# Pacing of the Pool queue's indirect DMAs: the row scatter into the slot scratch and the row gather from the y scratch

A Trainium2 kernel in raw Bass, reviewed for correctness before it was run.

## The reference

~~~python
import numpy as np
import jax
import jax.numpy as jnp
def _softmax(x, axis=-1):
    return jax.nn.softmax(x, axis=axis)
def _gelu(x):
    return jax.nn.gelu(x, approximate=True)
def _silu(x):
    return jax.nn.silu(x)
def _sigmoid(x):
    return jax.nn.sigmoid(x)
def _layernorm(x, axis=-1, eps=1e-05):
    m = jnp.mean(x, axis=axis, keepdims=True)
    v = jnp.var(x, axis=axis, keepdims=True)
    return (x - m) / jnp.sqrt(v + eps)
def _scatter_add(tgt, idx, src, axis=0):
    return tgt.at[idx].add(src)
def _segment_sum(src, seg, n):
    return jax.ops.segment_sum(src, seg, n)
kernel_name = 'mk_macaron_d1_jaxref_r8_ae8249'
def setup_inputs(seed: int=0):
    np.random.seed(seed)
    _w = jnp.asarray
    def _L0_attn_setup():
        import jax, jax.numpy as jnp
        import numpy as np
        B, L, H, U = (4, 512, 128, 128)
        key = jax.random.key(seed)
        k0, k1, k2, k3 = jax.random.split(key, 4)
        inputs = jax.random.normal(k0, (B, L, H), dtype=jnp.float32)
        W_rkv = jax.random.normal(k1, (H, 3 * U), dtype=jnp.float32) / np.sqrt(H)
        b_rkv = jnp.zeros((3 * U,), dtype=jnp.float32)
        W_o = jax.random.normal(k2, (U, H), dtype=jnp.float32) / np.sqrt(U)
        b_o = jnp.zeros((H,), dtype=jnp.float32)
        r_min, r_max = (0.9, 0.999)
        u = jax.random.uniform(k3, (U,), dtype=jnp.float32)
        nu_log = jnp.log(-0.5 * jnp.log(u * (r_max ** 2 - r_min ** 2) + r_min ** 2))
        gamma_log = jnp.zeros((U,), dtype=jnp.float32)
        return {'inputs': inputs, 'W_rkv': W_rkv, 'b_rkv': b_rkv, 'W_o': W_o, 'b_o': b_o, 'nu_log': nu_log, 'gamma_log': gamma_log}
    _L0_attn_in = _L0_attn_setup()
    def _L0_ffn_setup():
        import jax, jax.numpy as jnp
        import numpy as np
        EPS = 1e-06
        N_EXPERTS = 8
        def _rms_norm(x, scale, eps=EPS):
            mean_sq = jnp.mean(x.astype(jnp.float32) ** 2, axis=-1, keepdims=True)
            s = scale.astype(jnp.float32) * jax.lax.rsqrt(mean_sq + eps)
            return x * s.astype(x.dtype)
        def _dist2(x, y):
            nx = jnp.sum(x ** 2, axis=-1)[..., :, None]
            ny = jnp.sum(y ** 2, axis=-1)[..., None, :]
            return nx + ny - 2.0 * (x @ y.T)
        key = jax.random.key(seed)
        ks = jax.random.split(key, 5)
        dim, hidden, E = (128, 256, N_EXPERTS)
        x = jax.random.normal(ks[0], (4, 256, dim), dtype=jnp.float32)
        scale = jnp.ones((dim,), dtype=jnp.float32)
        centroids = jax.random.normal(ks[1], (E, dim), dtype=jnp.float32)
        up_w = jax.random.normal(ks[2], (E, dim, hidden * 2), dtype=jnp.float32) * dim ** (-0.5)
        down_w = jax.random.normal(ks[3], (E, hidden, dim), dtype=jnp.float32) * hidden ** (-0.5)
        return {'x': x, 'scale': scale, 'centroids': centroids, 'up_w': up_w, 'down_w': down_w}
    _L0_ffn_in = _L0_ffn_setup()
    _d = {'L0_attn_inputs': _L0_attn_in['inputs'], 'L0_attn_W_rkv': _L0_attn_in['W_rkv'], 'L0_attn_b_rkv': _L0_attn_in['b_rkv'], 'L0_attn_W_o': _L0_attn_in['W_o'], 'L0_attn_b_o': _L0_attn_in['b_o'], 'L0_attn_nu_log': _L0_attn_in['nu_log'], 'L0_attn_gamma_log': _L0_attn_in['gamma_log'], 'L0_ffn_scale': _L0_ffn_in['scale'], 'L0_ffn_centroids': _L0_ffn_in['centroids'], 'L0_ffn_up_w': _L0_ffn_in['up_w'], 'L0_ffn_down_w': _L0_ffn_in['down_w']}
    _x0 = _d['L0_attn_inputs']
    _d['L0_attn_inputs'] = jax.random.normal(jax.random.fold_in(jax.random.key(seed), 1), (8, 512, 128), dtype=_x0.dtype)
    del _x0
    return _d
def reference(L0_attn_inputs, L0_attn_W_rkv, L0_attn_b_rkv, L0_attn_W_o, L0_attn_b_o, L0_attn_nu_log, L0_attn_gamma_log, L0_ffn_scale, L0_ffn_centroids, L0_ffn_up_w, L0_ffn_down_w):
    def _L0_attn_ref(inputs, W_rkv, b_rkv, W_o, b_o, nu_log, gamma_log):
        import jax, jax.numpy as jnp
        import numpy as np
        B, L, H, U = (4, 512, 128, 128)
        rkv = jnp.einsum('blh,hu->blu', inputs, W_rkv) + b_rkv
        r, k, v = jnp.split(rkv, 3, axis=-1)
        r = jax.nn.sigmoid(r)
        k = jnp.exp(k)
        kv = k * v
        u = jnp.concatenate([kv, k], axis=-1)
        nu = jnp.exp(jnp.concatenate([nu_log, nu_log]))
        gamma = jnp.exp(nu_log + gamma_log) - 1.0
        lam = jnp.exp(-nu)
        a = jnp.broadcast_to(lam, u.shape)
        def combine(c1, c2):
            a1, x1 = c1
            a2, x2 = c2
            return (a1 * a2, x1 * a2 + x2)
        _, y = jax.lax.associative_scan(combine, (a, u), axis=1)
        u1, u2 = jnp.split(y, 2, axis=-1)
        x = (u1 + gamma * kv) / (u2 + gamma * k + 1e-06) * r
        return jnp.einsum('blu,uh->blh', x, W_o) + b_o
    def _L0_ffn_ref(x, scale, centroids, up_w, down_w):
        import jax, jax.numpy as jnp
        import numpy as np
        EPS = 1e-06
        N_EXPERTS = 8
        def _rms_norm(x, scale, eps=EPS):
            mean_sq = jnp.mean(x.astype(jnp.float32) ** 2, axis=-1, keepdims=True)
            s = scale.astype(jnp.float32) * jax.lax.rsqrt(mean_sq + eps)
            return x * s.astype(x.dtype)
        def _dist2(x, y):
            nx = jnp.sum(x ** 2, axis=-1)[..., :, None]
            ny = jnp.sum(y ** 2, axis=-1)[..., None, :]
            return nx + ny - 2.0 * (x @ y.T)
        skip = x
        xn = _rms_norm(x, scale)
        ids = jnp.argmin(_dist2(xn, centroids), axis=-1)
        out = jnp.zeros_like(x)
        for e in range(N_EXPERTS):
            h = jnp.einsum('bsd,dh->bsh', xn, up_w[e])
            a, g = jnp.split(h, 2, axis=-1)
            y = jnp.einsum('bsh,hd->bsd', a * jax.nn.silu(g), down_w[e])
            out = jnp.where((ids == e)[..., None], y, out)
        return out + skip
    x = L0_attn_inputs
    x = x + 0.5 * _L0_ffn_ref(_layernorm(x, axis=-1), L0_ffn_scale, L0_ffn_centroids, L0_ffn_up_w, L0_ffn_down_w)
    x = x + _L0_attn_ref(_layernorm(x, axis=-1), L0_attn_W_rkv, L0_attn_b_rkv, L0_attn_W_o, L0_attn_b_o, L0_attn_nu_log, L0_attn_gamma_log)
    x = x + 0.5 * _L0_ffn_ref(_layernorm(x, axis=-1), L0_ffn_scale, L0_ffn_centroids, L0_ffn_up_w, L0_ffn_down_w)
    return x
_drawn_inputs = setup_inputs
def setup_inputs(seed=0):
    import zlib
    import numpy as np
    out = dict(_drawn_inputs(seed))
    spreads = {'L0_attn_b_rkv': (0.0, 0.1),
     'L0_attn_b_o': (0.0, 0.1),
     'L0_attn_gamma_log': (0.0, 2.0),
     'L0_ffn_scale': (1.0, 0.2)}
    factors = {}
    for name, (base, spread) in spreads.items():
        noise = np.random.default_rng([zlib.crc32(name.encode()), seed]).standard_normal(out[name].shape)
        drawn = base * np.exp(spread * noise) if base else spread * noise
        out[name] = jnp.asarray(drawn.astype(out[name].dtype))
    for name, factor in factors.items():
        out[name] = (out[name] * factor).astype(out[name].dtype)
    return out
~~~

## The kernel before

This version passed the check below.

Parts that the change does not touch are left out, as marked.

~~~python
import concourse.bass as bass
import numpy as np
from concourse import mybir
from contextlib import ExitStack
F32 = mybir.dt.float32
F32R = mybir.dt.float32r
BF16 = mybir.dt.bfloat16
I32 = mybir.dt.int32
U8 = mybir.dt.uint8
ALU = mybir.AluOpType
ACT = mybir.ActivationFunctionType
AX = mybir.AxisListType
P = 128
B, L, D = 8, 512, 128
E, HID = 8, 256
TOKENS = B * L
TILES = TOKENS // P
BT = L // P
SLOT_TILES = TILES + E - 1
FFNS = 2
LN_EPS, RMS_EPS, DEN_EPS = 1e-5, 1e-6, 1e-6
LARGEST = 3.0e38
ROUND = 1.5 * 2.0 ** 23
GATHER_BUFS = 6
X1_GROUPS = ((0, 1), (1, 2), (2, 3), (3, 4), (4, 6), (6, 8))
SEED_AT = (0, 1, 2, 3, 5)
XT_BUFS = 3
HT_BUFS = 4
DOWN_LAG = 4
HID_BUFS = 3
OUT_GROUP = 3
OUT_RING = 4
OUT_BUFS = OUT_RING * OUT_GROUP
OUT_GROUPS = SLOT_TILES // OUT_GROUP
X_GROUPS = 4
X_TILES = TILES // X_GROUPS
ROW_GROUPS = 2
ROW_TILES = TILES // ROW_GROUPS
ROW_BATCHES = B // ROW_GROUPS
ROW_W = 144
ALPHA, BETA, TOKEN = D, D + 1, D + 2
XN_W = TOKEN
X1_W = D + 6
GROUPS2 = ((0, 2), (2, 4), (4, 6), (6, 8))
LOAD_TILES = 3
LOADS = SLOT_TILES // LOAD_TILES
REGION = TILES + 1
EMPTY = E * REGION
ROW_BYTES = 4 * ROW_W
TILE_BYTES = P * ROW_BYTES
def sure(batches):
    return -(-max(0, batches * L - E * (P - 1)) // P)
FIRST_LIST = sure(GROUPS2[2][1])
# ... lines 54 to 62 left out
def macaron(nc, x_in, w_rkv, b_rkv, w_o, b_o, nu_log, gamma_log, ffn_scale, centroids, up_w, down_w, out):
    xn_dram = nc.dram_tensor("xn_scratch", (TOKENS, XN_W), F32, kind="Internal").ap()
    slot_dram = nc.dram_tensor("slot_scratch", ((EMPTY + 1) * P, ROW_W), F32, kind="Internal").ap()
    y_dram = nc.dram_tensor("y_scratch", (SLOT_TILES * P, X1_W), F32, kind="Internal").ap()
# ... lines 67 to 72 left out
    with ExitStack() as ctx:
        def sb(name, shape, dt=F32):
            return ctx.enter_context(nc.sbuf_tensor(name, shape, dt))
        def pb(name):
            return ctx.enter_context(nc.psum_tensor(name, [P, 512], F32))
        def sem(name):
            return ctx.enter_context(nc.semaphore(name))
# ... lines 80 to 126 left out
        iota_j = sb("iota_j", [P, 1])
        n_groups = len(GROUPS2)
        n_levels = n_groups + 1
        n_segs = n_levels * E
# ... lines 131 to 207 left out
        score_ps = [[y_ps[0]] * 2 + [up_ps[0]] * 2 + [up_ps[1]] * 2 + [ht_ps[0], ht_ps[1]], [y_ps[0]] * B]
        rank2_ps = [(y_ps[0] if g < 3 else ht_ps[0])[:, TILES * E:2 * TILES * E] for g in range(len(GROUPS2))]
        count2_ps = [a[:, TILES * E // 2:TILES * E // 2 + E] for a in rank2_ps]
        r_ps, k_ps, v_ps, att_ps, den_ps, num_ps = up_ps[0], up_ps[1], ht_ps[0], ht_ps[1], tr[1], y_ps[1]
        x_loaded = [sem(f"x_loaded{b}") for b in range(B)]
        cent_loaded = sem("cent_loaded")
        cols_loaded = sem("cols_loaded")
        attw_loaded = sem("attw_loaded")
        up_loaded = sem("up_loaded")
        down_loaded = sem("down_loaded")
        const_made = sem("const_made")
        cent_made = sem("cent_made")
        cent_squared = sem("cent_squared")
        cent_scaled = sem("cent_scaled")
        pe_setup = sem("pe_setup")
        act_setup = sem("act_setup")
        dve_setup = sem("dve_setup")
        down_ready = sem("down_ready")
        dve_step = sem("dve_step")
        act_step = sem("act_step")
        args_ready = sem("args_ready")
        seed_ready = sem("seed_ready")
        rows_ready = sem("rows_ready")
        x1_args_ready = sem("x1_args_ready")
        x1_seeded = sem("x1_seeded")
        x1_rows_ready = sem("x1_rows_ready")
        x2_measured = sem("x2_measured")
        x2_args_ready = sem("x2_args_ready")
        x2_seeded = sem("x2_seeded")
        x2_rows_ready = sem("x2_rows_ready")
        xn_act_ready = sem("xn_act_ready")
        xn_pool_ready = sem("xn_pool_ready")
        xn_stored = sem("xn_stored")
        xn_transposed = sem("xn_transposed")
        xn_t_ready = sem("xn_t_ready")
        scored = sem("scored")
        onehot_ready = sem("onehot_ready")
        ranks_ready = sem("ranks_ready")
        in_slot_ready = sem("in_slot_ready")
        src_summed = sem("src_summed")
        route_ready = sem("route_ready")
        experts_ready = sem("experts_ready")
        lo_ready = sem("lo_ready")
        in_tile_ready = sem("in_tile_ready")
        tok_part_ready = sem("tok_part_ready")
        tile_gathered = [sem(f"tile_gathered{i}") for i in range(GATHER_BUFS)]
        rows_filled = sem("rows_filled")
        tokens_filled = sem("tokens_filled")
        prefilled = sem("prefilled")
        scattered = [sem(f"scattered{g}") for g in range(len(GROUPS2))]
        listed = sem("listed")
        padded = sem("padded")
        slots_loaded = [sem(f"slots_loaded{i}") for i in range(LOADS)]
        ab_ready = sem("ab_ready")
        ranks2_ready = sem("ranks2_ready")
        ranks2_read = sem("ranks2_read")
        onehot2_ready = sem("onehot2_ready")
        pos2_ready = sem("pos2_ready")
        base2_ready = sem("base2_ready")
        xt_transposed = sem("xt_transposed")
        xt_ready = sem("xt_ready")
        up_done = sem("up_done")
        silu_ready = sem("silu_ready")
        hid_ready = sem("hid_ready")
        ht_transposed = sem("ht_transposed")
        ht_ready = sem("ht_ready")
        down_done = sem("down_done")
        y_ready = sem("y_ready")
        y_measured = sem("y_measured")
        y_stored = [sem(f"y_stored{i}") for i in range(OUT_RING)]
        y_gathered = [sem(f"y_gathered{b}") for b in range(B)]
        xa_ready = sem("xa_ready")
        xa_transposed = sem("xa_transposed")
        xa_t_ready = sem("xa_t_ready")
        k_done = sem("k_done")
        r_done = sem("r_done")
        v_done = sem("v_done")
        ex_k_ready = sem("ex_k_ready")
        rk_read = sem("rk_read")
        ex_ready = sem("ex_ready")
        kv_ready = sem("kv_ready")
        u_k_ready = sem("u_k_ready")
        u_kv_ready = sem("u_kv_ready")
        den_done = sem("den_done")
        num_done = sem("num_done")
        den_ready = sem("den_ready")
        recip_ready = sem("recip_ready")
        quot_ready = sem("quot_ready")
        gate_ready = sem("gate_ready")
        att_done = sem("att_done")
        x2_ready = sem("x2_ready")
        out_stored = sem("out_stored")
        def xn_written(engine, f, b):
            if f == 0:
                engine.wait_ge(xn_act_ready, b + 1)
                engine.wait_ge(xn_pool_ready, b + 1)
            else:
                engine.wait_ge(xn_act_ready, B + b + 1)
        def tile_here(engine, f, j):
            if f:
                engine.wait_ge(slots_loaded[j // LOAD_TILES], 16 * LOAD_TILES)
            else:
                engine.wait_ge(tile_gathered[j % GATHER_BUFS], 16 * (j // GATHER_BUFS + 1))
        block = ctx.enter_context(nc.Block(no_gpsimd_drain=True))
        @block.sync
        def _(sp):
            for b in range(B):
                sp.dma_start(x[:, BT * b:BT * (b + 1), :], x_tiles[:, BT * b:BT * (b + 1), :]).then_inc(x_loaded[b], 16)
                if b == 0:
                    sp.dma_start(cent[:, :], centroids).then_inc(cent_loaded, 16)
                    sp.dma_start(scale_c, ffn_scale.rearrange("(p a) -> p a", a=1)).then_inc(cent_loaded, 16)
            for src, dst in ((nu_log, nu_c), (gamma_log, gam_c), (b_rkv[0:P], br_c), (b_rkv[P:2 * P], bk_c),
                             (b_rkv[2 * P:3 * P], bv_c)):
                sp.dma_start(dst, src.rearrange("(p a) -> p a", a=1)).then_inc(cols_loaded, 16)
            sp.dma_start(up_sb[:, :].rearrange("p (e h) -> p e h", e=E), up_w.rearrange("e d h -> d e h")).then_inc(up_loaded, 16)
            sp.dma_start(down_raw[:, :, :, :], down_w.rearrange("e (c p) d -> p e c d", p=P)).then_inc(down_loaded, 16)
            sp.dma_start(wrkv[:, :], w_rkv).then_inc(attw_loaded, 16)
            sp.dma_start(wo[:, :], w_o).then_inc(attw_loaded, 16)
            for t in range(BT):
                sp.dma_start(bo_row[:, t * D:(t + 1) * D], b_o.rearrange("(a d) -> a d", a=1)).then_inc(attw_loaded, 16)
            for b in range(B):
                xn_written(sp, 0, b)
                sp.wait_ge(ab_ready, 2 * (b // ROW_BATCHES + 1))
                here = slice(BT * b, BT * (b + 1))
                sp.dma_start(xn_tiles[:, here, :], rows_out[:, here, 0:XN_W]).then_inc(xn_stored, 16)
            sp.wait_ge(rows_filled, 1)
            sp.dma_start(slot_tiles[:, EMPTY, :], empty_row[:, :]).then_inc(prefilled, 16)
            for g in range(OUT_GROUPS):
                sp.wait_ge(y_measured, OUT_GROUP * (g + 1))
                s = OUT_GROUP * (g % OUT_RING)
                sp.dma_start(y_tiles[:, OUT_GROUP * g:OUT_GROUP * (g + 1), :],
                             y_out[:, s:s + OUT_GROUP, :]).then_inc(y_stored[g % OUT_RING], 16)
            def pad_tiles():
                sp.wait_ge(listed, 2)
                for e in range(E):
                    first = nc.values_load(pad_row[0:1, e:e + 1], engines=(mybir.EngineType.SP,), min_val=0,
                                           max_val=(EMPTY - 1) * TILE_BYTES,
                                           skip_runtime_bounds_check_because="a row in or just behind the tiles of an expert")
                    sp.dma_start(slot_bytes[bass.ds(first, TILE_BYTES)].rearrange("(p w) -> p w", p=P),
                                 empty_row[:, :].bitcast(U8)).then_inc(padded, 16)
            def load_tile(k):
                late = int(k >= FIRST_LIST)
                for g, (b0, b1) in enumerate(GROUPS2):
                    if k == (sure(b0) if g else 0):
                        sp.wait_ge(scattered[g], 16 * BT * (b1 - b0))
                if k == sure(B):
                    sp.wait_ge(padded, 16 * E)
                    sp.wait_ge(prefilled, 16)
                over, had = (min(B, ((n * ROW_W - 1) // (BT * X1_W) + 1) if n else 0) for n in (k + 1, k))
                if over > had:
                    xn_written(sp, 1, over - 1)
                    sp.wait_ge(xn_transposed, B + over)
                first = nc.values_load(tile_id[k:k + 1, late:late + 1], engines=(mybir.EngineType.SP,), min_val=0,
                                       max_val=EMPTY * TILE_BYTES, skip_runtime_bounds_check_because="cut at the empty tile")
                sp.dma_start(slot_rows2[:, k, :].bitcast(U8),
                             slot_bytes[bass.ds(first, TILE_BYTES)].rearrange("(p w) -> p w", p=P)
                             ).then_inc(slots_loaded[k // LOAD_TILES], 16)
            sp.wait_ge(listed, 1)
            for k in range(SLOT_TILES):
                if k == FIRST_LIST:
                    pad_tiles()
                load_tile(k)
            sp.wait_ge(out_stored, 16 * SLOT_TILES)
        @block.gpsimd
        def _(pool):
            step = Counter(pool, const_made)
            step.mark(pool.memset(ident[:, :], 0.0))
            step.mark(pool.memset(ones_b[:, :], 1.0))
            step.mark(pool.memset(ones_f[:, :], 1.0))
            step.mark(pool.memset(not_before[:, :], -1.0))
            made = step.mark(pool.memset(within[:, :, :], 1.0))
            step.after(made)
            step.mark(pool.affine_select(out=ident[:, :], in_=ident[:, :], compare_op=ALU.not_equal, fill=1.0,
                                         base=0, pattern=[[-1, P]], channel_multiplier=1))
            step.mark(pool.affine_select(out=not_before[:, :], in_=not_before[:, :], compare_op=ALU.is_ge, fill=0.0,
                                         base=0, pattern=[[-1, P]], channel_multiplier=1))
            step.mark(pool.memset(within[:, :, 0:1], 0.0))
            low = dict(allow_small_or_imprecise_dtypes=True)
            step.mark(pool.iota(iota_slot[:, :, :], [[1, P], [0, X_TILES]], base=0, channel_multiplier=0, **low))
            step.mark(pool.iota(iota_tile[:, :, :], [[1, SLOT_TILES], [0, TILES]], base=0, channel_multiplier=0, **low))
            step.mark(pool.iota(iota_part[:, :], [[0, 1]], base=1, channel_multiplier=1, **low))
            step.mark(pool.iota(iota_tok_tile[:, :], [[P, TILES]], base=0, channel_multiplier=0, **low))
            step.mark(pool.iota(rank_code[:, :, :], [[-1, E], [0, TILES]], base=E, channel_multiplier=0, **low))
            step.mark(pool.iota(iota_j[:, :], [[0, 1]], base=0, channel_multiplier=1, **low))
            step.mark(pool.iota(offset[:, 0, :], [[REGION * P, E]], base=0, channel_multiplier=0, **low))
            step.after(step.mark(pool.memset(empty_row[:, :], 0.0)))
            last_token = pool.to_reg(TOKENS - 1)
            pool.memset(empty_row[:, TOKEN:TOKEN + 1].bitcast(I32), TOKENS).then_inc(rows_filled, 1)
            for b in range(B):
                g, i0 = b // ROW_BATCHES, BT * (b % ROW_BATCHES)
                pool.wait_ge(rows_ready, g + 1)
                r = first_rows[g]
                for i in range(2, BT):
                    last = pool.tensor_scalar(rows_out[:, BT * b + i, 0:D], x[:, BT * b + i, :], r["val"][:, 1, i0 + i:i0 + i + 1],
                                              r["bias"][:, 1, i0 + i:i0 + i + 1], ALU.mult, ALU.add)
                last.then_inc(xn_pool_ready, 1)
            def gather_x(j):
                pool.indirect_dma_start(gathered[:, j % GATHER_BUFS, :], None, xn_dram,
                                        bass.IndirectOffsetOnAxis(ap=src_tok[:, j:j + 1], axis=0)
                                        ).then_inc(tile_gathered[j % GATHER_BUFS], 16)
            def scatter_rows(b):
                g = [b0 <= b < b1 for b0, b1 in GROUPS2].index(True)
                pool.wait_ge(pos2_ready, g + 1)
                xn_written(pool, 1, b)
                pool.wait_ge(ab_ready, 2 * (ROW_GROUPS + g + 1))
                for t in range(BT * b, BT * (b + 1)):
                    pool.indirect_dma_start(slot_dram, bass.IndirectOffsetOnAxis(ap=pos2[:, t:t + 1], axis=0),
                                            rows_out[:, t, :], None).then_inc(scattered[g], 16)
            def gather_y(t):
                pool.indirect_dma_start(x1[:, t, :], None, y_dram,
                                        bass.IndirectOffsetOnAxis(ap=pos_i[:, t:t + 1], axis=0)
                                        ).then_inc(y_gathered[t // BT], 16)
            def scatter_out(j):
                pool.wait_ge(y_ready, SLOT_TILES + j + 1)
                token = slot_rows2[:, j, TOKEN:TOKEN + 1].bitcast(I32)
                pool.indirect_dma_start(out_rows, bass.IndirectOffsetOnAxis(ap=token, axis=0),
                                        out_buf(1, j), None, bounds_check=last_token,
                                        oob_is_err=False).then_inc(out_stored, 16)
            pool.wait_ge(route_ready, 1)
            pool.wait_ge(xn_stored, 16 * B)
            for j in range(SLOT_TILES):
                if j >= GATHER_BUFS:
                    pool.wait_ge(xt_transposed, j - GATHER_BUFS + 1)
                    pool.wait_ge(base2_ready, j - GATHER_BUFS + 1)
                gather_x(j)
            pool.memset(rows_out[:, :, TOKEN + 1:ROW_W], 0.0).then_inc(tokens_filled, 1)
            pool.iota(rows_out[:, :, TOKEN:TOKEN + 1].bitcast(I32), [[P, TILES]], base=0, channel_multiplier=1).then_inc(tokens_filled, 1)
            for s in range(OUT_RING):
                pool.wait_ge(y_stored[s], 16 * sum(1 for g in range(OUT_GROUPS) if g % OUT_RING == s))
            def gather_tiles(t0, t1):
                for t in range(t0, t1):
                    gather_y(t)
            gather_tiles(0, 3 * BT)
            pool.wait_ge(k_done, 1)
            gather_tiles(3 * BT, 4 * BT)
            for b in range(4, B):
                pool.wait_ge(u_k_ready, b - 3)
                gather_tiles(b * BT, (b + 1) * BT)
            pool.wait_ge(tokens_filled, 2)
            for b in range(GROUPS2[-2][0]):
                scatter_rows(b)
            for b in range(GROUPS2[-2][0], B):
                scatter_rows(b)
            for j in range(SLOT_TILES):
                tile_here(pool, 1, j)
                scatter_out(j)
        @block.scalar
        def _(act):
            step = Counter(act, act_step)
            act.preload_act_table_set("natural_log_exp_and_others")
            def columns():
                act.wait_ge(cols_loaded, 16 * 5)
                a = step.mark(nc.scalar.activation(col_tmp[:, 0:1], nu_c, ACT.Exp))
                nc.scalar.activation(col_tmp[:, 1:2], nu_c, ACT.Exp, bias=gam_c).then_inc(act_setup, 1)
                step.after(a)
                nc.scalar.activation(lam[:, :], col_tmp[:, 0:1], ACT.Exp, scale=-1.0).then_inc(act_setup, 1)
                nc.scalar.mul(neg_br[:, :], br_c, -1.0).then_inc(act_setup, 1)
            def transposed_copy(f, b):
                n = B * f + b
                act.wait_ge(xn_transposed, n + 1)
                if n >= 2:
                    act.wait_ge(scored, n - 1)
                nc.scalar.copy(xn_t[:, n % 2, :], (tr[0] if f else tr[n % 2])[:, :]).then_inc(xn_t_ready, 1)
            def base_rows(f, j):
                tile_here(act, f, j)
                if f:
                    g = min(len(GROUPS2) - 1, ((j + 1) * D - 1) // (BT * ROW_W) // 2)
                    act.wait_ge(scattered[g], 16 * BT * (GROUPS2[g][1] - GROUPS2[g][0]))
                elif j >= OUT_BUFS:
                    g = j // OUT_GROUP
                    act.wait_ge(y_stored[g % OUT_RING], 16 * (g // OUT_RING))
                row = slot_rows(f, j)
                nc.scalar.activation(out_buf(f, j), row[:, 0:D], ACT.Identity, bias=row[:, BETA:BETA + 1],
                                     scale=row[:, ALPHA:ALPHA + 1]).then_inc(base2_ready, 1)
            def token_parts():
                act.wait_ge(in_tile_ready, 1)
                nc.scalar.activation(tok_id[:, SLOT_TILES:2 * SLOT_TILES, :], in_tile[:, :, :], ACT.Copy,
                                     scale=iota_part[:, :]).then_inc(tok_part_ready, 1)
            def seed(n, r):
                act.wait_ge(args_ready, n + 1)
                step.after(step.mark(nc.scalar.activation(r["log"][:, :, :], r["arg"][:, :, :], ACT.Ln)))
                nc.scalar.activation(r["val"][:, :, :], r["log"][:, :, :], ACT.Exp, scale=-0.5).then_inc(seed_ready, 1)
            def experts(f):
                def gate(j):
                    n = SLOT_TILES * f + j
                    act.wait_ge(up_done, n + 1)
                    if n >= 2:
                        act.wait_ge(hid_ready, n - 1)
                    nc.scalar.activation(silu[:, n % 2, :], up_ps[n % 2][:, HID:2 * HID], ACT.Silu).then_inc(silu_ready, 1)
                def h_copy(j):
                    n = SLOT_TILES * f + j
                    act.wait_ge(ht_transposed, n + 1)
                    if n >= HT_BUFS:
                        act.wait_ge(down_done, n - HT_BUFS + 1)
                    nc.scalar.copy(ht[:, n % HT_BUFS, :], ht_ps[n % 2][:, 0:2 * P]).then_inc(ht_ready, 1)
                for j in range(SLOT_TILES + 2):
                    if j < SLOT_TILES:
                        gate(j)
                    if j >= 2:
                        h_copy(j - 2)
                    if j < SLOT_TILES:
                        base_rows(f, j)
            def normalise_first(b):
                g, i0 = b // ROW_BATCHES, BT * (b % ROW_BATCHES)
                act.wait_ge(rows_ready, g + 1)
                r = first_rows[g]
                for i in range(2):
                    last = nc.scalar.activation(rows_out[:, BT * b + i, 0:D], x[:, BT * b + i, :], ACT.Identity,
                                                bias=r["bias"][:, 1, i0 + i:i0 + i + 1], scale=r["val"][:, 1, i0 + i:i0 + i + 1])
                last.then_inc(xn_act_ready, 1)
            act.wait_ge(cent_made, 1)
            nc.scalar.activation(cent_sq[:, :], cent_t[:, :], ACT.Square).then_inc(cent_squared, 1)
            transposed_copy(0, 0)
            transposed_copy(0, 1)
            seed(0, first_rows[0])
            transposed_copy(0, 2)
            normalise_first(0)
            transposed_copy(0, 3)
            normalise_first(1)
            transposed_copy(0, 4)
            seed(1, first_rows[1])
            normalise_first(2)
            transposed_copy(0, 5)
            normalise_first(3)
            transposed_copy(0, 6)
            normalise_first(4)
            normalise_first(5)
            transposed_copy(0, 7)
            normalise_first(6)
            normalise_first(7)
            columns()
            act.wait_ge(down_loaded, 16)
            nc.scalar.mul(down_half[:, :], down_raw[:, :, :, :].rearrange("p e c d -> p (e c d)"), 0.5).then_inc(down_ready, 1)
            act.preload_act_table_set("silu_and_others")
            token_parts()
            experts(0)
            act.preload_act_table_set("natural_log_exp_and_others")
            def keys(b):
                act.wait_ge(k_done, b + 1)
                if b >= 2:
                    act.wait_ge(kv_ready, b - 1)
                    act.wait_ge(den_done, b - 1)
                nc.scalar.activation(ex_k[:, b % 2, :], k_ps[:, :], ACT.Exp, bias=bk_c).then_inc(ex_k_ready, 1)
                act.wait_ge(r_done, b + 1)
                if b >= 1:
                    act.wait_ge(ex_ready, b)
                nc.scalar.activation(ex_r[:, :], r_ps[:, :], ACT.Exp, bias=neg_br[:, :], scale=-1.0).then_inc(rk_read, 1)
            def one_more(b):
                act.wait_ge(rk_read, b + 1)
                if b >= 2:
                    act.wait_ge(den_ready, b - 1)
                nc.scalar.activation(ex_r1[:, b % 2, :], ex_r[:, :], ACT.Identity, bias=1.0).then_inc(ex_ready, 1)
            def seed_x1(k):
                b0, b1 = X1_GROUPS[k]
                t = slice(BT * b0, BT * b1)
                act.wait_ge(x1_args_ready, k + 1)
                step.after(step.mark(nc.scalar.activation(m1["log"][:, t], m1["arg"][:, t], ACT.Ln)))
                nc.scalar.activation(m1["val"][:, t], m1["log"][:, t], ACT.Exp, scale=-0.5).then_inc(x1_seeded, 1)
            def seed_x2(g):
                b0, b1 = GROUPS2[g]
                t = slice(BT * b0, BT * b1)
                act.wait_ge(x2_args_ready, g + 1)
                step.after(step.mark(nc.scalar.activation(m2["log"][:, :, t], m2["arg"][:, :, t], ACT.Ln)))
                nc.scalar.activation(m2["val"][:, :, t], m2["log"][:, :, t], ACT.Exp, scale=-0.5).then_inc(x2_seeded, 1)
            def normalise(b):
                k = [b0 <= b < b1 for b0, b1 in X1_GROUPS].index(True)
                act.wait_ge(x1_rows_ready, k + 1)
                if b >= 2:
                    act.wait_ge(xa_transposed, b - 1)
                for t in range(BT):
                    at = slice(BT * b + t, BT * b + t + 1)
                    last = nc.scalar.activation(xa[:, b % 2, t, :], x1[:, BT * b + t, 0:D], ACT.Identity,
                                                bias=m1["bias"][:, at], scale=m1["val"][:, at])
                last.then_inc(xa_ready, 1)
            def xa_copy(b):
                act.wait_ge(xa_transposed, b + 1)
                if b >= 2:
                    act.wait_ge(v_done, b - 1)
                    act.wait_ge(r_done, b - 1)
                nc.scalar.copy(xa_t[:, b % 2, :], tr[0][:, :]).then_inc(xa_t_ready, 1)
            def x2_copy(b):
                act.wait_ge(att_done, b + 1)
                nc.scalar.copy(x1[:, BT * b:BT * (b + 1), 0:D],
                               att_ps[:, :].rearrange("p (t d) -> p t d", d=D)).then_inc(x2_ready, 1)
            def reciprocal_seed(b):
                act.wait_ge(den_ready, b + 1)
                if b >= 2:
                    act.wait_ge(gate_ready, b - 1)
                step.after(step.mark(nc.scalar.activation(recip[:, b % 2, :], den_r[:, b % 2, :], ACT.Ln)))
                nc.scalar.activation(recip[:, b % 2, :], recip[:, b % 2, :], ACT.Exp, scale=-1.0).then_inc(recip_ready, 1)
            def normalise_ffn(b):
                g = [b0 <= b < b1 for b0, b1 in GROUPS2].index(True)
                act.wait_ge(x2_rows_ready, g + 1)
                for t in range(BT):
                    at = slice(BT * b + t, BT * b + t + 1)
                    last = nc.scalar.activation(rows_out[:, BT * b + t, 0:D], x1[:, BT * b + t, 0:D], ACT.Identity,
                                                bias=m2["bias"][:, at], scale=m2["val"][:, 1, at])
                last.then_inc(xn_act_ready, 1)
            for i in range(B + 3):
                if 1 <= i <= B:
                    keys(i - 1)
                if i == 0:
                    seed_x1(0)
                if i < B:
                    normalise(i)
                if 1 <= i <= B:
                    one_more(i - 1)
                if i < B:
                    xa_copy(i)
                if i in (5, 7, 9):
                    seed_x2((i - 5) // 2)
                if i in (6, 8, 10):
                    normalise_ffn(i - 6)
                    normalise_ffn(i - 5)
                if 3 <= i:
                    x2_copy(i - 3)
                if 2 <= i < B + 2:
                    reciprocal_seed(i - 2)
                if i in SEED_AT:
                    seed_x1(SEED_AT.index(i) + 1)
                if 3 <= i:
                    transposed_copy(1, i - 3)
            seed_x2(n_groups - 1)
            for b in range(*GROUPS2[-1]):
                normalise_ffn(b)
            act.preload_act_table_set("silu_and_others")
            experts(1)
        @block.vector
        def _(dve):
            step = Counter(dve, dve_step)
            v = nc.vector
            def row_moments(r, k, i, row):
# ... lines 640 to 692 left out
            def choose(f, b0, b1):
# ... lines 694 to 717 left out
                if f == 1:
                    last.then_inc(onehot2_ready, 1)
                elif b1 == B:
                    last.then_inc(onehot_ready, 1)
            def first_room():
                step.mark(v.memset(seg_start[:, 0:1], 0.0))
                step.after(step.mark(v.memset(seg_step[:, n_segs:n_segs + 1], float(2 * EMPTY))))
            def place(g):
                b0, b1 = GROUPS2[g]
                t0, n = BT * b0, BT * (b1 - b0)
                tokens = slice(t0, t0 + n)
                ranks = rank2_ps[g][:, 0:E * n].rearrange("p (e t) -> p e t", t=n)
                at = slot[:, :, :].rearrange("p e t -> p (e t)")[:, E * t0:E * (t0 + n)].rearrange("p (e t) -> p e t", t=n)
                before = offset[:, g, :].unsqueeze(2).to_broadcast([P, E, n])
                if g == 0:
                    dve.wait_ge(const_made, 15)
                dve.wait_ge(ranks2_ready, g + 1)
                part = step.mark(v.tensor_tensor(at, ranks, before, ALU.add))
                v.tensor_tensor(offset[:, g + 1, :], count2_ps[g], offset[:, g, :], ALU.add).then_inc(ranks2_read, 1)
                step.after(part)
# ... lines 738 to 821 left out
            def experts(f):
# ... lines 823 to 848 left out
                for j in range(SLOT_TILES + DOWN_LAG):
# ... lines 850 to 853 left out
                    if j + 2 < SLOT_TILES:
                        x_scaled(j + 2)
                    if f == 0 and j >= DOWN_LAG:
                        y_moments(j - DOWN_LAG)
            def set_up():
# ... lines 859 to 929 left out
            def x1_args(k):
                b0, b1 = X1_GROUPS[k]
                t = slice(BT * b0, BT * b1)
                for b in range(b0, b1):
                    dve.wait_ge(y_gathered[b], 16 * BT)
                mean_a, sq_a, mean_b, sq_b = (x1[:, t, D + c] for c in (1, 2, 4, 5))
                step.mark(v.tensor_tensor(m1["sum"][:, t], mean_a, mean_b, ALU.add))
# ... lines 937 to 953 left out
            def group(g):
                return slice(BT * GROUPS2[g][0], BT * GROUPS2[g][1])
            def x2_args(g):
                t = group(g)
                dve.wait_ge(x2_measured, GROUPS2[g][1])
                mean_a, sq_a, mean_b, sq_b = (x1[:, t, D + c] for c in (1, 2, 4, 5))
                step.mark(v.tensor_tensor(m2["sum"][:, t], mean_a, mean_b, ALU.add))
# ... lines 961 to 1063 left out
            x2_rows(n_groups - 1)
            choose(1, *GROUPS2[-1])
            x2_residual(n_groups - 1)
            experts(1)
        @block.tensor
        def _(pe):
# ... lines 1070 to 1090 left out
            def score_batch(f, b):
                n = B * f + b
                pe.wait_ge(xn_t_ready, n + 1)
                if f and b >= 2 and b % 2 == 0:
                    pe.wait_ge(ranks2_read, b // 2)
                for t in range(BT):
# ... lines 1097 to 1112 left out
            def ranks2(g):
                b0, b1 = GROUPS2[g]
                n = BT * (b1 - b0)
                pe.wait_ge(onehot2_ready, g + 1)
# ... lines 1117 to 1131 left out
            def experts(f):
# ... lines 1133 to 1139 left out
                def up(j):
# ... lines 1141 to 1146 left out
                    if j + 2 < SLOT_TILES:
                        if f and j + 2 == FIRST_LIST:
                            pe.wait_ge(experts_ready, 3)
                        expert[j + 2] = load_expert(f, j + 2)
                def h_t(j):
                    n = SLOT_TILES * f + j
                    pe.wait_ge(hid_ready, n + 1)
                    if n >= 2:
                        pe.wait_ge(ht_ready, n - 1)
                    if f and j < 2:
                        pe.wait_ge(ranks2_read, 4)
                    for c in range(2):
# ... lines 1159 to 1248 left out
            pe.wait_ge(dve_setup, 2)
            pe.wait_ge(y_gathered[0], 16 * BT)
            warm_up(tr[0], 12)
            for i in range(B + 3):
# ... lines 1253 to 1275 left out
                if i in (5, 7, 9):
                    ranks2((i - 5) // 2)
            for b in range(*GROUPS2[-1]):
                score_batch(1, b)
            experts(1)
_INS = ['L0_attn_inputs', 'L0_attn_W_rkv', 'L0_attn_b_rkv', 'L0_attn_W_o', 'L0_attn_b_o', 'L0_attn_nu_log',
        'L0_attn_gamma_log', 'L0_ffn_scale', 'L0_ffn_centroids', 'L0_ffn_up_w', 'L0_ffn_down_w']
def kernel(**inputs):
# ... lines 1284 to 1287 left out
    for name in _INS:
        a = np.ascontiguousarray(inputs[name])
        arrays[f"in_{name}"] = a
        args.append(nc.dram_tensor(f"in_{name}", a.shape, mybir.dt.from_np(a.dtype), kind="ExternalInput").ap())
    out = nc.dram_tensor("out", (B, L, D), F32, kind="ExternalOutput").ap()
# ... lines 1293 to 1296 left out
~~~

## The change

The change limits how many indirect DMAs the Pool queue keeps outstanding. Before each scatter in `scatter_rows` after the first two of a group, and each gather in `gather_tiles` after the first two, Pool waits until all but the most recent transfer of that group, or of the gathers, have completed, so about two of a group, or of the gathers, are in flight at once. It reuses the existing completion semaphores `scattered[g]` and `y_gathered[b]`. The data moved, the addresses and the final counts that consumers wait for stay the same.

~~~diff
--- before.py
+++ after.py
@@ -410,8 +410,11 @@
                 pool.wait_ge(pos2_ready, g + 1)
                 xn_written(pool, 1, b)
                 pool.wait_ge(ab_ready, 2 * (ROW_GROUPS + g + 1))
                 for t in range(BT * b, BT * (b + 1)):
+                    before = t - BT * GROUPS2[g][0] - 1
+                    if before > 0:
+                        pool.wait_ge(scattered[g], 16 * before)
                     pool.indirect_dma_start(slot_dram, bass.IndirectOffsetOnAxis(ap=pos2[:, t:t + 1], axis=0),
                                             rows_out[:, t, :], None).then_inc(scattered[g], 16)
             def gather_y(t):
                 pool.indirect_dma_start(x1[:, t, :], None, y_dram,
@@ -435,8 +438,12 @@
             for s in range(OUT_RING):
                 pool.wait_ge(y_stored[s], 16 * sum(1 for g in range(OUT_GROUPS) if g % OUT_RING == s))
             def gather_tiles(t0, t1):
                 for t in range(t0, t1):
+                    if t >= 2 and t % BT >= 2:
+                        pool.wait_ge(y_gathered[t // BT], 16 * (t % BT - 1))
+                    elif t >= 2:
+                        pool.wait_ge(y_gathered[t // BT - 1], 16 * (t % BT + 3))
                     gather_y(t)
             gather_tiles(0, 3 * BT)
             pool.wait_ge(k_done, 1)
             gather_tiles(3 * BT, 4 * BT)
~~~

## The check

The check is the build for the chip, then a run in the instruction-level simulator with its race detector on. The run must end, and the outputs must be finite and agree with the reference within bounds. The ways it can end:

A. it passes
B. a data race: two accesses to the same memory (SBUF, PSUM or DRAM) that nothing orders, a PSUM bank conflict among them
C. a semaphore race: a wait that different increments can meet, or an increment or clear that is not ordered with a wait and can change what the wait sees
D. deadlock or hang: instructions wait on each other for ever, whether the build finds the cycle, the simulator stops, or the run times out
E. NaN or inf turns up in an output or on the way
F. wrong values: finite, but they differ from the reference by more than the check allows
G. a read of memory that was never written or still holds another tile's data, or an access out of bounds
H. the build refuses the kernel: no space, an operand or instruction that the hardware rules do not allow, or a check of the builder such as low-precision accumulation
I. the chip stops the program with an error

## The review, before the run

The diff adds only waits on the Pool queue. No operand, shape, dtype, buffer or increment changes, so the questions are whether the new waits can be met and what each one means when it is met.

**Deadlock.** Every new wait names increments of DMAs that Pool has already issued.
- In `scatter_rows`, with i = t − BT·b0, the wait is for 16·(i−1) when i DMAs have been issued. A group has 8 tiles, so i runs 0..7 and the largest wait is 96 with 112 promised.
- In `gather_tiles`, t%4 = 2 waits for 16 with 2 issued. t%4 = 3 waits for 32 with 3 issued. t%4 = 0 waits for 48 of the previous batch with 4 issued. t%4 = 1 waits for 64 of 64.
- t = 0 and t = 1 skip the wait, and index `t // BT - 1` is never negative because that branch needs t ≥ 4.
- At t = 12, `pool.wait_ge(k_done, 1)` comes first. It concerns batch 0, whose four gathers were issued earlier. The `u_k_ready` waits keep their places.

No cycle appears.

**Final counts.** `scattered[g]` still ends at 16·8 = 128, and `load_tile` and `base_rows` wait for exactly that. `y_gathered[b]` still ends at 64, which `x1_args` and the tensor engine wait for. These waits remain full-count.

**Memory.** `slot_dram`, `rows_out`, `y_dram` and `x1` have the same readers and writers as before. The added waits cannot remove an ordering, so no data race, unwritten read or wrong value follows from them. PSUM is untouched.

**Meaning of the new waits.** This is the place that deserves the least trust. Take `scatter_rows` at i = 2, where `before` is 1.
- Pool has issued scatters 0 and 1, both with `.then_inc(scattered[g], 16)`, and nothing has waited between them. It now executes `pool.wait_ge(scattered[g], 16 * before)`, that is ≥ 16.
- Either DMA's 16, or a mixture of their per-engine increments, meets that wait. Nothing orders the completion of scatter 0 before that of scatter 1.
- At i = 3 the wait for 32 has three contributors. DMA 0 is known complete only if the earlier wait meant what was intended.

The gathers repeat the pattern: at t = 2, `16 * (t % BT - 1)` = 16 with tiles 0 and 1 both outstanding on `y_gathered[0]`. Of the four residues of t modulo 4, only t%4 = 1 waits for a total.

The Trainium skill's page "DMA: Bandwidth & Descriptors" says DMA completion is not FIFO per issuing engine. It also says that two in-flight DMAs sharing a semaphore can satisfy an intermediate count before the first has landed; its advice is one semaphore per in-flight slot.

The rest of the visible kernel follows that discipline. `tile_gathered` has one semaphore per gather buffer. `y_stored` has one per ring place. `slots_loaded`, `scattered` and `y_gathered` are awaited only at their full totals, as are `xn_stored`, `padded` and `out_stored`. No visible wait in the earlier version takes a partial DMA count with a later DMA on the same semaphore outstanding. Intermediate waits such as `dve.wait_ge(const_made, 15)` are on engine instructions, which complete in queue order.

No later memory access relies on the partial waits, so the values should stay right even if a wait is met early. A race detector that checks semaphores would still report a wait whose value can come from different increments. The remaining doubt is whether it treats DMAs on one Pool queue as completing in order, which would let the change pass.

**Build.** Wait values are plain Python integers of at most 96. A new wait precedes the DMA instead of changing its operands. Space is unchanged.

A 0.22, B 0.02, C 0.70, D 0.03, E 0.00, F 0.01, G 0.01, H 0.01, I 0.00.

Forecast: C.

## The result

The version failed with a semaphore race.

~~~text
SemaphoreRace: Pool (I-596) waits for semaphore $196 y_gathered0 >= 16, which can be met by Pool (I-590) (incremented it to 16) and also by Pool (I-593) (incremented it to 32): on hardware the wait may pass after either.
~~~

## The repair

A later version passed the same check. Against the failing version:

~~~diff
--- before.py
+++ after.py
@@ -404,22 +404,21 @@
             def gather_x(j):
                 pool.indirect_dma_start(gathered[:, j % GATHER_BUFS, :], None, xn_dram,
                                         bass.IndirectOffsetOnAxis(ap=src_tok[:, j:j + 1], axis=0)
                                         ).then_inc(tile_gathered[j % GATHER_BUFS], 16)
             def scatter_rows(b):
                 g = [b0 <= b < b1 for b0, b1 in GROUPS2].index(True)
                 pool.wait_ge(pos2_ready, g + 1)
                 xn_written(pool, 1, b)
                 pool.wait_ge(ab_ready, 2 * (ROW_GROUPS + g + 1))
+                if b > GROUPS2[g][0]:
+                    pool.wait_ge(scattered[g], 16 * BT * (b - GROUPS2[g][0]))
                 for t in range(BT * b, BT * (b + 1)):
-                    before = t - BT * GROUPS2[g][0] - 1
-                    if before > 0:
-                        pool.wait_ge(scattered[g], 16 * before)
                     pool.indirect_dma_start(slot_dram, bass.IndirectOffsetOnAxis(ap=pos2[:, t:t + 1], axis=0),
                                             rows_out[:, t, :], None).then_inc(scattered[g], 16)
             def gather_y(t):
                 pool.indirect_dma_start(x1[:, t, :], None, y_dram,
                                         bass.IndirectOffsetOnAxis(ap=pos_i[:, t:t + 1], axis=0)
                                         ).then_inc(y_gathered[t // BT], 16)
             def scatter_out(j):
                 pool.wait_ge(y_ready, SLOT_TILES + j + 1)
                 token = slot_rows2[:, j, TOKEN:TOKEN + 1].bitcast(I32)
@@ -433,26 +432,23 @@
                     pool.wait_ge(xt_transposed, j - GATHER_BUFS + 1)
                     pool.wait_ge(base2_ready, j - GATHER_BUFS + 1)
                 gather_x(j)
             pool.memset(rows_out[:, :, TOKEN + 1:ROW_W], 0.0).then_inc(tokens_filled, 1)
             pool.iota(rows_out[:, :, TOKEN:TOKEN + 1].bitcast(I32), [[P, TILES]], base=0, channel_multiplier=1).then_inc(tokens_filled, 1)
             for s in range(OUT_RING):
                 pool.wait_ge(y_stored[s], 16 * sum(1 for g in range(OUT_GROUPS) if g % OUT_RING == s))
             def gather_tiles(t0, t1):
                 for t in range(t0, t1):
-                    if t >= 2 and t % BT >= 2:
-                        pool.wait_ge(y_gathered[t // BT], 16 * (t % BT - 1))
-                    elif t >= 2:
-                        pool.wait_ge(y_gathered[t // BT - 1], 16 * (t % BT + 3))
                     gather_y(t)
-            gather_tiles(0, 3 * BT)
-            pool.wait_ge(k_done, 1)
-            gather_tiles(3 * BT, 4 * BT)
+            for b in range(4):
+                if b:
+                    pool.wait_ge(y_gathered[b - 1], 16 * BT)
+                gather_tiles(b * BT, (b + 1) * BT)
             for b in range(4, B):
                 pool.wait_ge(u_k_ready, b - 3)
                 gather_tiles(b * BT, (b + 1) * BT)
             pool.wait_ge(tokens_filled, 2)
             for b in range(GROUPS2[-2][0]):
                 scatter_rows(b)
             for b in range(GROUPS2[-2][0], B):
                 scatter_rows(b)
             for j in range(SLOT_TILES):
~~~

## Which parts matter

Each of these was run through the same check:

- only the part of the repair at lines 413 to 416 (from `for t in range(BT * b, BT * (b + 1)):`) of the failing version: failed with a semaphore race, as before
- only the part of the repair at lines 442 to 449 (from `if t >= 2 and t % BT >= 2:`) of the failing version: failed with a semaphore race ("SemaphoreRace: Pool (I-703) waits for semaphore $157 scattered0 >= 16, which can be met by Pool (I-697) (incremented it to 16) and also by Pool (I-700) (incremented it to 32): on hardware the wait may pass after either.")

## Why

**The fault.** The added waits in `gather_tiles` and `scatter_rows` ask for a partial count on a semaphore that several DMAs in flight share.

In `gather_tiles` each `gather_y(t)` adds 16 to `y_gathered[t // BT]`, and `BT` is 4. At t = 0 and t = 1 neither added wait applies, so Pool issues two gathers on `y_gathered[0]` with no wait between them on either one's completion. At t = 2 the line `pool.wait_ge(y_gathered[t // BT], 16 * (t % BT - 1))` asks for 16.

That is the wait in the message. On `y_gathered0` the added lines ask for 16 at t = 2, 32 at t = 3, 48 at t = 4 and 64 at t = 5, so `y_gathered0 >= 16` is trip t = 2 only. The only increments issued by then are those of t = 0 and t = 1, which the tool counts as "incremented it to 16" and "incremented it to 32". Both DMAs may be outstanding, no wait orders their completions, and by the tool's message either one can supply 16. The wait therefore does not say which gather has finished.

The same arithmetic makes 32 of 48 at t = 3 and 48 of 64 at t = 4 partial counts. Only the residue t % 4 = 1 waits for all 64.

`scatter_rows` has the same fault independently. In group 0 at t = 2, `before` is 1 and `pool.wait_ge(scattered[g], 16 * before)` asks for 16 with two scatters outstanding. The gathers come earlier in Pool's code, and their race is the one reported.

**The repair.** Two pieces are needed, and the runs of parts decide this. With only the scatter piece the check fails as before. With only the gather piece it fails on `scattered0 >= 16`.

- In `scatter_rows` the per-tile wait goes. One wait for `16 * BT * (b - GROUPS2[g][0])` stands before the second batch of a group. It asks for 64 when exactly four scatters have been issued, and the fifth cannot be issued until it passes. All four must be complete, so no other set of increments meets it.
- In `gather_tiles` both per-tile waits go. Before batches 1, 2 and 3 Pool waits for `16 * BT` on `y_gathered[b - 1]`, the full total of a semaphore that gets no further increments.

This cures the race, because each new wait now covers every DMA issued on its semaphore so far. It also changes the pacing: up to four transfers of a batch are issued together instead of about two. For batches 4 to 7 Pool waits on `u_k_ready` and no longer on `y_gathered`.

Deleting the partial waits without putting the batch waits in their place gives back the earlier version, which passed. The batch waits thus keep some pacing and are not needed for a pass. The repair also drops `pool.wait_ge(k_done, 1)`. That wait stood in the earlier passing version and has no part in the reported race.

**Not settled.** No run removes `k_done` by itself. Whether the pacing is of use on a chip, or helps timing, is not shown.

## On a chip

The wait really is ambiguous on a chip: the Trainium skill's page "DMA: Bandwidth & Descriptors" says that nothing orders DMAs across the 16 DMA engines and that two in flight on one semaphore can fill a partial count before the first has landed. Going by the code shown, the readers of the gathered and scattered rows wait for the full totals, so wrong data is not expected and the harm is that a wait may pass while several earlier transfers are each still partly outstanding, so that more than about two can be in flight. No chip run is shown.

## The review in hindsight

The forecast was right. The deciding step was to separate what a wait counts from which DMA it proves complete: "at t = 2, `16 * (t % BT - 1)` = 16 with tiles 0 and 1 both outstanding on `y_gathered[0]`". That is the wait the tool reported. The comparison with the kernel's other visible DMA waits, which take full totals or use a semaphore per buffer, supported it.

The review worked out the scatter first and treated the gathers as a repeat of the pattern, whereas the gathers come first in Pool's code and were reported. The scatter suspicion was still correct, as the run with only the gather piece repaired shows.

Its remaining doubt was whether the checker takes DMAs on one Pool queue as completing in order. The message answers that it does not.

## What to carry to other kernels

When a change limits DMAs in flight by waiting on an existing completion semaphore, list for each wait every DMA that can have been issued on that semaphore before the wait passes and compare their total with the value awaited. If the value is less than the total, a different DMA may meet it, even when all of them come from one queue. Wait for the full total of what can have been issued, or give each slot in flight its own semaphore. When the same pattern stands in two places, repair both: here either repair without the other still failed.
